# A change to a kernel

A Trainium2 kernel in Tile for eight cores. Each change is traced through the code before it is run; then its result is given, and at the end why.

## The inputs

From the reference program:

~~~python
kernel_name = 'mk_decoder_postln_d1_seqx_r8_92580d'
~~~

The reference program's inputs, by name, type and shape, before any split over the cores:

~~~text
x: bfloat16 [32, 56, 128]
ctx_1024: bfloat16 [32, 1500, 128]
L0_attn_w_qkv: bfloat16 [128, 384]
L0_attn_proj_matrix: bfloat16 [16, 8, 32]
L0_attn_w_out: bfloat16 [128, 128]
L0_attn_b_out: bfloat16 [128]
L0_xattn_Wq: bfloat16 [128, 128]
L0_xattn_bq: bfloat16 [128]
L0_xattn_Wk: bfloat16 [128, 128]
L0_xattn_bk: bfloat16 [128]
L0_xattn_Wv: bfloat16 [128, 128]
L0_xattn_bv: bfloat16 [128]
L0_xattn_Wo: bfloat16 [128, 128]
L0_xattn_bo: bfloat16 [128]
L0_ffn_W1: bfloat16 [128, 512]
L0_ffn_b1: bfloat16 [512]
L0_ffn_quantum_phases: bfloat16 [512]
L0_ffn_quantum_weights_real: bfloat16 [512]
L0_ffn_quantum_weights_imag: bfloat16 [512]
L0_ffn_W2: bfloat16 [512, 128]
L0_ffn_b2: bfloat16 [128]
~~~

## The kernel

This version passes the check below.

~~~python
import contextlib
import numpy as np
import ml_dtypes
import concourse.bass as bass
from concourse import mybir
BF = mybir.dt.bfloat16
F32 = mybir.dt.float32
ACT = mybir.ActivationFunctionType
ALU = mybir.AluOpType
ENG = mybir.EngineType
NQ = 56
NB = 4
KC = 125
NC = 12
EPS = 1e-5
MAGIC = 12582912.0
TWO_PI = float(2.0 * np.pi)
SCALE = float(1.0 / np.sqrt(8.0))
def input_shard_spec():
    core = ("core_a", "core_b", "hbm")
    return {"x": (core, None, None), "ctx_1024": (core, None, None)}
def _constants():
    p = np.arange(128)[:, None]
    ident = np.eye(128)
    kvmask = (p // 32 == (np.arange(32)[None] // 8)).astype(np.float32)
    pmask = (p // 8 == np.arange(16)[None]).astype(np.float32)
    eps = np.float32(1e-8)
    parts = []
    for _ in range(3):
        h = np.float32(ml_dtypes.bfloat16(eps))
        parts.append(h)
        eps = np.float32(eps - h)
    zep = np.zeros((128, 32))
    zep[0:3] = np.array(parts)[:, None]
    return np.concatenate([ident, kvmask, pmask, zep], 1).astype(ml_dtypes.bfloat16)
def kernel(tc, ins, outs):
    nc = tc.nc
    out = outs[0]
    x, ctx = ins["x"], ins["ctx_1024"]
    ca = nc.inline_tensor(_constants(), name="masks")
    with contextlib.ExitStack() as es:
        one = es.enter_context(tc.tile_pool(name="one", bufs=1))
        wk = es.enter_context(tc.tile_pool(name="wk", bufs=3))
        pp = es.enter_context(tc.tile_pool(name="pp", bufs=5))
        ps_o = es.enter_context(tc.tile_pool(name="ps_o", bufs=1, space=bass.MemoryType.PSUM))
        ps_m = es.enter_context(tc.tile_pool(name="ps_m", bufs=3, space=bass.MemoryType.PSUM))
        head = es.enter_context(contextlib.ExitStack())
        ps_h = head.enter_context(tc.tile_pool(name="ps_h", bufs=4, space=bass.MemoryType.PSUM))
        es.enter_context(tc.manual_schedule(engines={ENG.PE, ENG.Activation, ENG.DVE, ENG.Pool, ENG.SP}))
        tiles = []
        def mtile(shape, dtype, tag, name):
            tiles.append(name)
            return ps_m.tile(shape, dtype, tag=tag, name=name)
        def mm(o, l, r, start=True, stop=True, **kw):
            return nc.tensor.matmul(o, l, r, start=start, stop=stop, skip_group_check=True, **kw)
        def mmc(o, l, r, start=True, stop=True):
            m = l.shape[-1]
            for j in range(0, m, 32):
                e = min(j + 32, m)
                mm(o[j:e], l[:, j:e], r, start, stop)
        def vcopy(o, i):
            return nc.vector.tensor_copy(out=o, in_=i)
        def acopy(o, i):
            return nc.scalar.copy(out=o, in_=i)
        def flat(t):
            return t.rearrange("p a b -> p (a b)")
        xt = one.tile([128, 2, 128], BF, name="xt")
        nc.vector.memset(xt[:], 0.0)
        xv = x.rearrange("(a b) n d -> b n a d", b=2)
        csa = one.tile([128, 208], BF, name="csa")
        ident, kvmask, pmask = csa[:, 0:128], csa[:, 128:160], csa[:, 160:176]
        zep = csa[:, 176:208]
        wqkv = one.tile([128, 384], BF, name="wqkv")
        proj = one.tile([128, 32], BF, name="proj")
        wraw = one.tile([128, 4, 128], BF, name="wraw")
        wkraw = wraw[:, 3, :]
        wout = one.tile([128, 128], BF, name="wout")
        w1 = one.tile([128, 512], BF, name="w1")
        w2 = one.tile([128, 4, 128], BF, name="w2")
        rows = one.tile([32, 128], BF, name="rows")
        brow = one.tile([128, 3, 128], BF, name="brow")
        b1row = one.tile([128, 512], BF, name="b1row")
        nc.vector.memset(rows[:], 0.0)
        nc.vector.memset(brow[:], 0.0)
        KEY = [0, 0, 0, 4]
        cT = [one.tile([128, 1504], BF, name=f"cT{b}") for b in range(NB)]
        wT = one.tile([128, 3, 128], BF, name="wT")
        wvT, wqT, woT = (wT[:, i, :] for i in range(3))
        wkh = one.tile([128, 16, 128], BF, name="wkh")
        vv = [one.tile([128, NC, 8, 32], BF, name=f"vv{b}") for b in range(NB)]
        va = [one.tile([128, 4, 64], BF, name=f"va{b}") for b in range(NB)]
        def rows_of(b):
            return slice(64 * (b % 2), 64 * (b % 2) + NQ)
        crows = ctx.rearrange("b k d -> (b k) d")
        def load_ctx(b, lo, hi):
            r = 1500 * b - KEY[b]
            nc.sync.dma_start_transpose(out=cT[b][:, lo:hi], in_=crows[r + lo:r + hi])
        def load_w(e, i, n):
            e.dma_start(out=wraw[:, i, :], in_=ins["L0_xattn_" + n][:, :])
        nc.scalar.preload_act_table_set("natural_log_exp_and_others")
        nc.sync.dma_start(out=csa[:], in_=ca[:, :])
        nc.sync.dma_start(out=xt[0:NQ], in_=xv[0])
        nc.sync.dma_start(out=xt[64:64 + NQ], in_=xv[1])
        nc.gpsimd.dma_start(out=proj[:], in_=ins["L0_attn_proj_matrix"].rearrange("h d f -> (h d) f"))
        nc.sync.dma_start(out=wqkv[:], in_=ins["L0_attn_w_qkv"][:, :])
        load_w(nc.gpsimd, 3, "Wk")
        load_w(nc.gpsimd, 0, "Wv")
        load_w(nc.gpsimd, 1, "Wq")
        nc.gpsimd.dma_start(out=brow[0:1, 0, :], in_=ins["L0_attn_b_out"][None, :])
        nc.gpsimd.dma_start(out=rows[0:1, :], in_=ins["L0_xattn_bq"][None, :])
        load_ctx(0, 0, 752)
        load_ctx(0, 752, 1504)
        nc.sync.dma_start(out=wout[:], in_=ins["L0_attn_w_out"][:, :])
        nc.sync.dma_start(out=rows[1:2, :], in_=ins["L0_xattn_bv"][None, :])
        for i, n in enumerate(("quantum_phases", "quantum_weights_real", "quantum_weights_imag")):
            nc.sync.dma_start(out=rows[4 + 4 * i:8 + 4 * i, :], in_=ins["L0_ffn_" + n].rearrange("(c p) -> c p", p=128))
        load_ctx(1, 0, 1504)
        load_w(nc.sync, 2, "Wo")
        load_ctx(2, 0, 1504)
        load_ctx(3, 0, 1504)
        nc.sync.dma_start(out=brow[0:1, 1, :], in_=ins["L0_xattn_bo"][None, :])
        nc.sync.dma_start(out=brow[0:1, 2, :], in_=ins["L0_ffn_b2"][None, :])
        nc.gpsimd.memset(vv[0][:, :, :, 16:32], 1.0)
        for g in range(4):
            hs = slice(4 * g, 4 * g + 4)
            nc.gpsimd.tensor_tensor(out=wkh[:, hs], in0=wkraw.unsqueeze(1).broadcast_to([128, 4, 128]),
                                    in1=pmask[:, hs].unsqueeze(2).broadcast_to([128, 4, 128]), op=ALU.mult)
        for b in range(1, 4):
            nc.gpsimd.memset(vv[b][:, :, :, 16:32], 1.0)
        for b in (2, 3):
            nc.gpsimd.memset(va[b][:], 0.0)
            nc.gpsimd.memset(va[b][rows_of(b), :, 32:64], 1.0)
        nc.gpsimd.memset(b1row[:], 0.0)
        mhalf = one.tile([128, 1], F32, name="mhalf")
        nc.vector.memset(mhalf[:], -0.5)
        epsc = one.tile([128, 1], F32, name="epsc")
        nc.vector.memset(epsc[:], EPS)
        ones = one.tile([128, 128], BF, name="ones")
        nc.vector.memset(ones[:], 1.0)
        for b in range(2):
            nc.vector.memset(va[b][:], 0.0)
            nc.vector.memset(va[b][rows_of(b), :, 32:64], 1.0)
        x1b = one.tile([128, 2, 128], BF, name="x1b")
        x2b = one.tile([128, 2, 128], BF, name="x2b")
        x2T = one.tile([128, 2, 128], BF, name="x2T")
        frac = one.tile([128, 2, 4, 128], F32, name="frac")
        ob = one.tile([128, 2, 128], BF, name="ob")
        mine = one.tile([128, 2, 128], BF, name="mine")
        last = one.tile([128, 128], BF, name="last")
        got = one.tile([128, 8, 256], BF, name="got")
        gotl = one.tile([128, 8, 128], BF, name="gotl")
        nc.vector.memset(x1b[:], 0.0)
        pbd = one.tile([128, 16, 32], BF, name="pbd")
        vecs = one.tile([128, 32], F32, name="vecs")
        qbd = [one.tile([128, 16, NQ], BF, name=f"qbd{b}") for b in range(NB)]
        def rstd_of(mv, sl, on_act, name):
            rs = wk.tile([128, 1], F32, tag="rs", name="rs" + name)
            if on_act:
                nc.scalar.activation(out=rs[sl], in_=mv[sl, 1:2], func=ACT.Ln, bias=epsc[sl])
                nc.scalar.activation(out=rs[sl], in_=rs[sl], func=ACT.Exp, scale=-0.5)
            else:
                nc.gpsimd.tensor_scalar(out=rs[sl], in0=mv[sl, 1:2], scalar1=EPS, scalar2=None, op0=ALU.add)
                nc.gpsimd.tensor_tensor(out=rs[sl], in0=rs[sl], in1=mhalf[sl], op=ALU.pow)
            return rs
        def stats(r, sl, name):
            st = wk.tile([128, 6], F32, tag="st", name="st" + name)
            mv = wk.tile([128, 2], F32, tag="mv", name="mv" + name)
            nc.vector.bn_stats(out=st[sl], in_=r)
            nc.vector.bn_aggr(out=mv[sl], in_=st[sl])
            return mv
        def normed(o, py, sl, mv, rs):
            nc.vector.tensor_scalar(out=o, in0=py, scalar1=mv[sl, 0:1], scalar2=rs[sl], op0=ALU.subtract, op1=ALU.mult)
        def transpose(o, i, col):
            k, m = i.shape[0], i.shape[-1]
            idn = ident[0:k, 0:k] if k == 128 or i.base_partition() == 0 else ident[64:64 + k, 64:64 + k]
            if not col:
                return nc.tensor.transpose(o, i, idn)
            for j in range(0, m, 32):
                e = min(j + 32, m)
                nc.tensor.transpose(o[j:e], i[:, j:e], idn)
        def query(b, pq2, first, tile, tag):
            qs = wk.tile([128, NQ], BF, tag="qs", name="qs")
            nc.vector.tensor_scalar(out=qs[:], in0=pq2, scalar1=vecs[:, 0:1], scalar2=None, op0=ALU.add)
            if not first:
                yield 70, 200, 0
            for u in range(2):
                pg = tile([128, 8, NQ], F32, tag=tag, name="pg")
                for h in range(8):
                    (mm if first else mmc)(pg[:, h, :], wkh[:, 8 * u + h, :], qs[:])
                (acopy if first and u else vcopy)(qbd[b][:, 8 * u:8 * u + 8], pg[:])
                if not first or u:
                    yield 240, 540, 0
        qf = [one.tile([128, 4, 128], BF, name=f"qf{a}") for a in range(2)]
        kfs = [None, None]
        def features(a, first):
            t_ = (lambda o, i: nc.tensor.transpose(o, i, ident)) if first else (lambda o, i: transpose(o, i, True))
            m_ = mm if first else mmc
            tile, tag = (ps_h.tile, "h") if first else (mtile, "m")
            px = tile([128, 128], BF, tag=tag, name="px")
            t_(px[:], xt[:, a, :])
            xT = wk.tile([128, 128], BF, tag="xT", name="xT")
            vcopy(xT[:], px[:])
            yield 70, 150, 0
            pq = tile([128, 2, 128], F32, tag=tag, name="pq")
            m_(pq[:, 0, :], wqkv[:, 128:256], xT[:])
            m_(pq[:, 1, :], wqkv[:, 0:128], xT[:])
            pv = tile([128, 128], F32, tag=tag, name="pv")
            m_(pv[:], xT[:], wqkv[:, 256:384])
            kqT = wk.tile([128, 2, 128], BF, tag="kqT", name="kqT")
            cp = acopy if first else vcopy
            cp(kqT[:], pq[:])
            for b in (2 * a, 2 * a + 1):
                s = rows_of(b)
                cp(va[b][s, :, 0:32], pv[s].rearrange("p (c j) -> p c j", c=4))
            yield 200, 750, 0
            ke = wk.tile([128, 512], BF, tag="ke", name="ke")
            kr = wk.tile([128, 512], BF, tag="kr", name="kr")
            qe = wk.tile([128, 4, 128], BF, tag="qe", name="qe")
            if first:
                pk = [ps_h.tile([128, 256], F32, tag="h", name="pk") for i in range(2)]
                for i in range(2):
                    mm(pk[i][:], kqT[:, 0, :], flat(pbd[:, 8 * i:8 * i + 8, :]))
            else:
                pk = tile([128, 512], F32, tag=tag, name="pk")
                m_(pk[:], kqT[:, 0, :], flat(pbd[:]))
                nc.scalar.activation(out=ke[:], in_=pk[:], func=ACT.Exp)
                yield 260, 0, 1500
                nc.vector.tensor_scalar(out=ke[:], in0=ke[:], scalar1=1.0, scalar2=None, op0=ALU.min)
                nc.vector.scalar_tensor_tensor(out=kr[:], in0=pk[:], scalar=1.0, in1=ke[:], op0=ALU.add, op1=ALU.max)
            pf = tile([128, 4, 128], F32, tag=tag, name="pf")
            for c in range(4):
                m_(pf[:, c, :], flat(pbd[:, 4 * c:4 * c + 4, :]), kqT[:, 1, :])
            if first:
                for i in range(2):
                    ci, cj = slice(256 * i, 256 * i + 256), slice(256 - 256 * i, 512 - 256 * i)
                    nc.scalar.activation(out=ke[:, ci], in_=pk[i][:], func=ACT.Exp)
                    nc.vector.tensor_scalar(out=kr[:, cj], in0=pk[1 - i][:], scalar1=0.0, scalar2=None, op0=ALU.max)
                nc.vector.tensor_scalar(out=ke[:], in0=ke[:], scalar1=1.0, scalar2=None, op0=ALU.min)
            nc.scalar.activation(out=qe[:], in_=pf[:], func=ACT.Exp)
            kfs[a] = (ke, kr) if first else (kr,)
            yield 270, 950, 600
            nc.vector.tensor_scalar(out=qe[:], in0=qe[:], scalar1=1.0, scalar2=None, op0=ALU.min)
            for w in ((slice(0, 64), slice(64, 128)) if first else (slice(0, 128),)):
                nc.vector.scalar_tensor_tensor(out=qf[a][:, :, w], in0=pf[:, :, w], scalar=1.0, in1=qe[:, :, w],
                                               op0=ALU.add, op1=ALU.max)
                yield 0, 950, 0
        def attend(b, first):
            a, h, sl = b // 2, 64 * (b % 2), rows_of(b)
            w = sl
            tile, tag = (ps_h.tile, "h") if first else (mtile, "m")
            m_ = mm if first else mmc
            pkv = tile([128, 8, 32], F32, tag=tag, name="pkv")
            for c in range(4):
                for i, f in enumerate(kfs[a]):
                    m_(flat(pkv[:, 2 * c:2 * c + 2, :]), f[:, 128 * c:128 * c + 128], va[b][:, c, :],
                       i == 0 and (not first or c == 0), i == len(kfs[a]) - 1)
            km = wk.tile([128, 8, 32], BF, tag="kvm", name="kvm")
            nc.vector.tensor_tensor(out=km[:], in0=pkv[:], in1=kvmask.unsqueeze(1).broadcast_to([128, 8, 32]),
                                    op=ALU.mult)
            yield 140, 340, 0
            pa = tile([128, 2, NQ], F32, tag=tag, name="pa")
            for c in range(4):
                mm(pa[32 * c:32 * c + 32, 1, :], zep, ones[:, 0:NQ], True, False)
            for t in (1, 0):
                for c in range(4):
                    mm(pa[32 * c:32 * c + 32, t, :], km[:, 2 * c + t, :], qf[a][:, c, w], False, True)
            zr = wk.tile([128, NQ], F32, tag="zr", name="zr")
            nc.vector.reciprocal(out=zr[:], in_=pa[:, 1, :])
            aT = wk.tile([128, NQ], BF, tag="aT", name="aT")
            nc.vector.tensor_tensor(out=aT[:], in0=pa[:, 0, :], in1=zr[:], op=ALU.mult)
            if first:
                py = tile([128, 128], F32, tag=tag, name="py")
                m_(py[sl], ones[:, 0:NQ], brow[:, 0, :], True, False)
                m_(py[sl], ident[:, sl], xt[:, a, :], False, False)
            yield 110, 680, 0
            if not first:
                py = tile([128, 128], F32, tag=tag, name="py")
                m_(py[sl], ones[:, 0:NQ], brow[:, 0, :], True, False)
                m_(py[sl], ident[:, sl], xt[:, a, :], False, False)
            m_(py[sl], aT[:], wout[:], False, True)
            mv = stats(py[sl], sl, "a")
            rs = rstd_of(mv, sl, first, "a")
            if not first:
                yield 210, 400, 850
            normed(x1b[sl, a, :], py[sl], sl, mv, rs)
            yield 0, 320, 0
            pt = tile([128, 128], BF, tag=tag, name="pt")
            if first:
                nc.tensor.transpose(pt[:, sl], x1b[sl, a, :], ident[sl, sl])
            else:
                transpose(pt[:], x1b[:, a, :], True)
            x1T = wk.tile([128, NQ], BF, tag="x1T", name="x1T")
            vcopy(x1T[:], pt[:, sl])
            yield 70, 100, 0
            pq2 = tile([128, NQ], F32, tag=tag, name="pq2")
            m_(pq2[:], wqT, x1T[:])
            yield from query(b, pq2[:], first, tile, tag)
        def keys(b, c):
            return cT[b][:, KEY[b] + KC * c:KEY[b] + KC * c + KC]
        def values(b, first):
            for g in range(3):
                p = (ps_h.tile if first else mtile)([128, 4, 128], F32, tag="h" if first else "m", name="pvv")
                for c in range(4):
                    (mm if first else mmc)(p[:KC, c, :], keys(b, 4 * g + c), wvT)
                (acopy if first else vcopy)(vv[b][:KC, 4 * g:4 * g + 4, :, 0:16],
                                            p[:KC].rearrange("k c (g d) -> k c g d", d=16))
                yield 270, 600, 0
        turnb = one.tile([128, 4, NQ], F32, name="turnb")
        def after(b, po, last):
            a, h, sl = b // 2, 64 * (b % 2), rows_of(b)
            col = not last
            oc = wk.tile([128, 4, NQ], BF, tag="oc", name="oc")
            vcopy(flat(oc[:]), po[:])
            yield 0, 350, 0
            pot = mtile([128, 4, 4, 32], BF, tag="m", name="pot")
            for i in range(4):
                transpose(pot[sl, 2 * (i % 2) + i // 2].rearrange("p a b -> p (a b)"), oc[:, i, :], col)
            rec = wk.tile([128, 4, 4], F32, tag="rec", name="rec")
            nc.vector.reciprocal(out=rec[sl], in_=pot[sl, :, :, 16])
            o5 = ob[sl, a, :].rearrange("p (r j s d) -> p r j s d", r=2, j=4, s=2)
            for s in range(2):
                nc.vector.tensor_tensor(out=o5[:, :, :, s, :], in0=pot[sl, 2 * s:2 * s + 2, :, 8 * s:8 * s + 8],
                                        in1=rec[sl, 2 * s:2 * s + 2].unsqueeze(3).broadcast_to([NQ, 2, 4, 8]), op=ALU.mult)
            yield 270, 700, 0
            pt = mtile([128, 128], BF, tag="m", name="pto")
            if last:
                nc.tensor.transpose(pt[:, sl], ob[sl, a, :], ident[sl, sl])
            else:
                transpose(pt[:], ob[:, a, :], True)
            oT = wk.tile([128, NQ], BF, tag="oT", name="oT")
            nc.vector.tensor_scalar(out=oT[:], in0=pt[:, sl], scalar1=vecs[:, 1:2], scalar2=None, op0=ALU.add)
            yield 70, 200, 0
            py = mtile([128, 128], F32, tag="m", name="pyx")
            m_ = mmc if col else mm
            m_(py[sl], ones[:, 0:NQ], brow[:, 1, :], True, False)
            m_(py[sl], ident[:, sl], x1b[:, a, :], False, False)
            m_(py[sl], oT[:], woT, False, True)
            mv = stats(py[sl], sl, "b")
            rs = rstd_of(mv, sl, False, "b")
            yield 210, 400, 850
            normed(x2b[sl, a, :], py[sl], sl, mv, rs)
            yield 0, 320, 0
            pt = mtile([128, 128], BF, tag="m", name="ptx")
            if last:
                nc.tensor.transpose(pt[:, sl], x2b[sl, a, :], ident[sl, sl])
            else:
                transpose(pt[:], x2b[:, a, :], True)
            vcopy(x2T[:, a, sl], pt[:, sl])
            yield 70, 100, 0
            ph = mtile([128, 4, NQ], F32, tag="m", name="ph")
            for c in range(4):
                cs = slice(128 * c, 128 * c + 128)
                m_(ph[:, c, :], b1row[:, cs], ones[:, 0:NQ], True, False)
                m_(ph[:, c, :], w1[:, cs], x2T[:, a, sl], False, True)
            t = wk.tile([128, 4, NQ], F32, tag="t", name="t")
            n = wk.tile([128, 4, NQ], F32, tag="n", name="n")
            e = nc.vector if last else nc.gpsimd
            nc.vector.scalar_tensor_tensor(out=t[:], in0=ph[:], scalar=0.1 / TWO_PI, in1=turnb[:], op0=ALU.mult, op1=ALU.add)
            e.tensor_scalar(out=n[:], in0=t[:], scalar1=MAGIC, scalar2=MAGIC, op0=ALU.add, op1=ALU.subtract)
            e.tensor_tensor(out=frac[:, a, :, sl], in0=t[:], in1=n[:], op=ALU.subtract)
            yield 260, 350, 0
        turn = one.tile([128, 4], F32, name="turn")
        tmp = one.tile([128, 4], F32, name="tmp")
        sc = one.tile([128, 2, 4], F32, name="sc")
        def phases():
            p = nc.gpsimd
            p.tensor_scalar(out=turn[:], in0=vecs[:, 4:8], scalar1=1.0 / TWO_PI, scalar2=None, op0=ALU.mult)
            p.tensor_scalar(out=tmp[:], in0=turn[:], scalar1=MAGIC, scalar2=MAGIC, op0=ALU.add, op1=ALU.subtract)
            p.tensor_tensor(out=sc[:, 0, :], in0=turn[:], in1=tmp[:], op=ALU.subtract)
            p.tensor_scalar(out=sc[:, 1, :], in0=sc[:, 0, :], scalar1=0.25, scalar2=None, op0=ALU.add)
            p.tensor_copy(out=turnb[:], in_=sc[:, 0, :].unsqueeze(2).broadcast_to([128, 4, NQ]))
            p.tensor_scalar(out=tmp[:], in0=sc[:, 1, :], scalar1=MAGIC, scalar2=MAGIC, op0=ALU.add, op1=ALU.subtract)
            p.tensor_tensor(out=sc[:, 1, :], in0=sc[:, 1, :], in1=tmp[:], op=ALU.subtract)
        def load_vecs():
            pv = mtile([128, 32], BF, tag="m", name="pvec")
            nc.tensor.transpose(pv[:], rows[:], ident[0:32, 0:32])
            vcopy(vecs[:], pv[:])
        f0, s0, s1 = features(0, True), attend(0, True), attend(1, False)
        v0 = values(0, True)
        next(f0)
        for i in range(2):
            hs = slice(8 * i, 8 * i + 8)
            nc.vector.tensor_tensor(
                out=pbd[:, hs], in0=proj[:].unsqueeze(1).broadcast_to([128, 8, 32]),
                in1=pmask[:, hs].unsqueeze(2).broadcast_to([128, 8, 32]), op=ALU.mult)
        next(f0)
        next(f0)
        next(f0)
        next(s0)
        next(f0)
        pw = mtile([128, 2, 128], BF, tag="m", name="pw")
        for i in range(2):
            nc.tensor.transpose(pw[:, i, :], wraw[:, i, :], ident)
        acopy(wT[:, 0:2], pw[:])
        next(v0)
        next(s0)
        next(v0)
        load_vecs()
        next(s0)
        next(v0)
        next(s1)
        next(s0)
        next(s0)
        pw = mtile([128, 128], BF, tag="m", name="pwo")
        nc.tensor.transpose(pw[:], wraw[:, 2, :], ident)
        vcopy(woT, pw[:])
        phases()
        head.close()
        main = es.enter_context(contextlib.ExitStack())
        ps_s = main.enter_context(tc.tile_pool(name="ps_s", bufs=2, space=bass.MemoryType.PSUM, reuse_waits="tile"))
        STEP, OWN = 830, 580
        side = []
        clock = {"pe": 0, "dve": 0, "next": 0}
        freed = [0] * 3
        def add(deadline, g, ready=0, first=True):
            side.append([deadline, g, ready, first])
            side.sort(key=lambda e: (not e[3], e[0]))
        def part(e):
            took = len(tiles)
            try:
                p, d, late = next(e[1])
            except StopIteration:
                side.remove(e)
                return
            clock["pe"] += p
            clock["dve"] = max(clock["dve"], clock["pe"] + 250) + d if d else clock["dve"]
            e[2] = max(clock["dve"] if d else 0, clock["pe"] + 250) + 150 + late
            for _ in range(len(tiles) - took):
                freed.append(e[2] + (400 if late else 0))
        def step(i):
            clock["next"] = max(clock["pe"] - 100, clock["next"]) + STEP
            clock["pe"] = max(clock["pe"], clock["next"] - STEP) + OWN
            end = clock["next"]
            while clock["pe"] < end:
                able = [e for e in side if e[2] <= clock["pe"]]
                if not able or freed[-3] > clock["pe"]:
                    break
                part(able[0])
        def finish(deadline):
            while any(e[0] <= deadline for e in side):
                first = min((e for e in side if e[0] <= deadline), key=lambda e: e[2])
                clock["pe"] = max(clock["pe"], first[2])
                part(first)
        def both(f, *gs):
            yield from f
            for d, g in gs:
                add(d, g, clock["dve"])
        nc.gpsimd.dma_start(out=b1row[0:1, :], in_=ins["L0_ffn_b1"][None, :])
        nc.gpsimd.dma_start(out=w1[:], in_=ins["L0_ffn_W1"][:, :])
        nc.gpsimd.dma_start(out=w2[:], in_=ins["L0_ffn_W2"].rearrange("(c p) d -> p c d", p=128))
        def clears():
            for t in (ob, x2b):
                nc.vector.memset(t[:], 0.0)
                yield 0, 150, 0
            for h in (NQ, 64 + NQ):
                nc.vector.memset(x2T[:, :, h:h + 8], 0.0)
                nc.vector.memset(frac[:, :, :, h:h + 8], 0.0)
                yield 0, 200, 0
            for t in (mine, last):
                nc.vector.memset(t[:], 0.0)
                yield 0, 150, 0
        add(12, clears(), 0, False)
        add(12, s1)
        add(11.5, values(1, False), 0, False)
        add(22, both(features(1, False), (24, attend(2, False)), (36, attend(3, False))))
        add(23, values(2, False), 0, False)
        add(35, values(3, False), 0, False)
        pend = []
        cur = [None]
        def flush():
            b, c, pt_ = pend.pop(0)
            if c == 0:
                cur[0] = ps_o.tile([128, 224], F32, tag="o", name=f"po{b}")
            po = cur[0]
            for r in range(2):
                for j in range(4):
                    g = 4 * r + j
                    mm(po[32 * j:32 * j + 32, 112 * r:112 * r + 112], vv[b][:KC, c, g, :], pt_[:KC, 112 * g:112 * g + 112],
                       c == 0 and r == 0, c == NC - 1)
            if c == NC - 1 and b < NB - 1:
                g = after(b, po, False)
                next(g)
                add(12 * b + 36, g, clock["dve"])
        for b in range(NB):
            finish(12 * b)
            for c in range(NC):
                s = ps_s.tile([128, 2, 512], F32, tag="s", name="s")
                pb = pp.tile([128, 896], BF, tag="p", name="p")
                for u in range(2):
                    mmc(s[:KC, u, 0:448], keys(b, c), flat(qbd[b][:, 8 * u:8 * u + 8]))
                nc.scalar.activation(out=pb[:KC].rearrange("p (u k) -> p u k", u=2), in_=s[:KC, :, 0:448],
                                     func=ACT.Exp, scale=SCALE)
                pend.append((b, c, pb))
                if len(pend) > 2:
                    flush()
                step(12 * b + c)
        while pend:
            flush()
        finish(1000)
        main.close()
        cc = es.enter_context(tc.collective(replica_groups=[list(range(8))], shared_outs=[got[:], gotl[:]], sems=2))
        ps_t = es.enter_context(tc.tile_pool(name="ps_t", bufs=4, space=bass.MemoryType.PSUM, reuse_waits="tile"))
        sn = one.tile([128, 2, 4], F32, name="sn")
        av = one.tile([128, 4], F32, name="av")
        dA = one.tile([128, 4, 128], BF, name="dA")
        sb = one.tile([128, 2, 4, 128], BF, name="sb")
        wr, wi = vecs[:, 8:12], vecs[:, 12:16]
        def amplitudes():
            p = nc.gpsimd
            nc.scalar.activation(out=sn[:], in_=sc[:], func=ACT.Sin, scale=TWO_PI)
            p.tensor_tensor(out=av[:], in0=sn[:, 1, :], in1=wr, op=ALU.mult)
            p.tensor_tensor(out=tmp[:], in0=sn[:, 0, :], in1=wi, op=ALU.mult)
            p.tensor_tensor(out=av[:], in0=av[:], in1=tmp[:], op=ALU.add)
            p.tensor_tensor(out=av[:], in0=av[:], in1=wi, op=ALU.mult)
            p.tensor_scalar(out=av[:], in0=av[:], scalar1=0.1, scalar2=None, op0=ALU.mult)
        def sines(a, w):
            nc.scalar.activation(out=sb[:, a, :, w], in_=frac[:, a, :, w], func=ACT.Sin, scale=TWO_PI)
        def ffn(a, w, o):
            n = w.stop - w.start
            pz = ps_t.tile([128, 4, n], F32, tag="t", name="pz")
            for c in range(4):
                cs = slice(128 * c, 128 * c + 128)
                mm(pz[:, c, :], b1row[:, cs], ones[:, 0:n], c == 0, False)
                mm(pz[:, c, :], w1[:, cs], x2T[:, a, w], False, False)
            for c in range(4):
                mm(pz[:, c, :], dA[:, c, :], sb[:, a, c, w], False, True)
            ab = wk.tile([128, 4, 128], BF, tag="ab", name="ab")
            nc.scalar.activation(out=ab[:, :, 0:n], in_=pz[:], func=ACT.Relu)
            yield
            py = mtile([128, 128], F32, tag="m", name="pyf")
            mm(py[w], ones[:, 0:n], brow[:, 2, :], True, False)
            mm(py[w], ident[:, w], x2b[:, a, :], False, False)
            for c in range(4):
                mm(py[w], ab[:, c, 0:n], w2[:, c, :], False, c == 3)
            mv = stats(py[w], w, "c")
            rs = rstd_of(mv, w, False, "c")
            yield
            normed(o, py[w], w, mv, rs)
            yield
        def send(o, i, sem):
            inc = cc.remote_dma_broadcast_einops(o, i, remote_sem=sem, repeat="R p f -> S p R f")
            cc.wait_inc(sem, inc, acquire=[o])
        ov = out.rearrange("(r a b) n d -> b a n r d", a=2, b=2)
        def store(b, i):
            nc.sync.dma_start(out=ov[b % 2, b // 2], in_=i)
        g3 = after(3, cur[0], True)
        f0, f2 = ffn(0, slice(0, 128), mine[:, 0, :]), ffn(1, slice(0, 64), mine[0:64, 1, :])
        f3 = ffn(1, slice(64, 128), last[64:128, :])
        next(g3)
        amplitudes()
        sines(0, slice(0, 128))
        sines(1, slice(0, 64))
        next(g3)
        for c in range(4):
            nc.scalar.activation(out=dA[:, c, :], in_=ident, func=ACT.Copy, scale=av[:, c:c + 1])
        next(g3)
        next(g3)
        next(f0)
        next(f2)
        next(g3)
        next(g3)
        next(g3)
        sines(1, slice(64, 128))
        next(f0)
        next(f2)
        next(f3)
        next(f0)
        next(f2)
        send(got[:], flat(mine[:]), cc.sems[0])
        next(f3)
        for b in range(3):
            store(b, got[rows_of(b), :, 128 * (b // 2):128 * (b // 2) + 128])
        next(f3)
        send(gotl[:], last[:], cc.sems[1])
        store(3, gotl[rows_of(3)])
~~~

## The check

Each version is built for the chip and then run in the instruction-level simulator with its race detector on. The run must end, and the outputs must be finite and agree with the reference within bounds. A version can fail by a data race, a semaphore race, a deadlock, NaN or inf, wrong values, a read of memory that it has not written, or a refusal by the build. The simulator fills memory that was never written with NaN and refuses most reads of bytes that still belong to an earlier tile. Tile gives a tile its slot at its first write; tiles of one tag take their slots in the order in which the code first writes them, while other ready work may be reordered; a deadlock over slots is found when the kernel is built.

## Change 1, to the kernel above

~~~diff
--- before.py
+++ after.py
@@ -84,9 +84,11 @@
         nc.vector.memset(brow[:], 0.0)
         KEY = [0, 0, 0, 4]
         cT = [one.tile([128, 1504], BF, name=f"cT{b}") for b in range(NB)]
-        wT = one.tile([128, 3, 128], BF, name="wT")
-        wvT, wqT, woT = (wT[:, i, :] for i in range(3))
+        wT = one.tile([128, 2, 128], BF, name="wT")
+        wvT, woT = (wT[:, i, :] for i in range(2))
         wkh = one.tile([128, 16, 128], BF, name="wkh")
+        wqk = one.tile([128, 16, 128], BF, name="wqk")
+        bqb = one.tile([128, NQ], BF, name="bqb")
         vv = [one.tile([128, NC, 8, 32], BF, name=f"vv{b}") for b in range(NB)]
         va = [one.tile([128, 4, 64], BF, name=f"va{b}") for b in range(NB)]
         def rows_of(b):
@@ -120,12 +122,11 @@
         load_ctx(3, 0, 1504)
         nc.sync.dma_start(out=brow[0:1, 1, :], in_=ins["L0_xattn_bo"][None, :])
         nc.sync.dma_start(out=brow[0:1, 2, :], in_=ins["L0_ffn_b2"][None, :])
-        nc.gpsimd.memset(vv[0][:, :, :, 16:32], 1.0)
         for g in range(4):
             hs = slice(4 * g, 4 * g + 4)
             nc.gpsimd.tensor_tensor(out=wkh[:, hs], in0=wkraw.unsqueeze(1).broadcast_to([128, 4, 128]),
                                     in1=pmask[:, hs].unsqueeze(2).broadcast_to([128, 4, 128]), op=ALU.mult)
-        for b in range(1, 4):
+        for b in range(4):
             nc.gpsimd.memset(vv[b][:, :, :, 16:32], 1.0)
         for b in (2, 3):
             nc.gpsimd.memset(va[b][:], 0.0)
@@ -178,18 +179,19 @@
             for j in range(0, m, 32):
                 e = min(j + 32, m)
                 nc.tensor.transpose(o[j:e], i[:, j:e], idn)
-        def query(b, pq2, first, tile, tag):
-            qs = wk.tile([128, NQ], BF, tag="qs", name="qs")
-            nc.vector.tensor_scalar(out=qs[:], in0=pq2, scalar1=vecs[:, 0:1], scalar2=None, op0=ALU.add)
-            if not first:
-                yield 70, 200, 0
+        def query(b, first, tile, tag):
+            m_ = mm if first else mmc
+            pg = []
             for u in range(2):
-                pg = tile([128, 8, NQ], F32, tag=tag, name="pg")
+                pg.append(tile([128, 8, NQ], F32, tag=tag, name="pg"))
                 for h in range(8):
-                    (mm if first else mmc)(pg[:, h, :], wkh[:, 8 * u + h, :], qs[:])
-                (acopy if first and u else vcopy)(qbd[b][:, 8 * u:8 * u + 8], pg[:])
-                if not first or u:
-                    yield 240, 540, 0
+                    m_(pg[u][:, h, :], wkh[:, 8 * u + h, :], bqb[:], h == 0, False)
+            x1T = yield
+            for u in range(2):
+                for h in range(8):
+                    m_(pg[u][:, h, :], wqk[:, 8 * u + h, :], x1T, False, True)
+                (acopy if first and u else vcopy)(qbd[b][:, 8 * u:8 * u + 8], pg[u][:])
+                yield
         qf = [one.tile([128, 4, 128], BF, name=f"qf{a}") for a in range(2)]
         kfs = [None, None]
         def features(a, first):
@@ -284,6 +286,9 @@
                 yield 210, 400, 850
             normed(x1b[sl, a, :], py[sl], sl, mv, rs)
             yield 0, 320, 0
+            q = query(b, first, tile, tag)
+            if first:
+                next(q)
             pt = tile([128, 128], BF, tag=tag, name="pt")
             if first:
                 nc.tensor.transpose(pt[:, sl], x1b[sl, a, :], ident[sl, sl])
@@ -292,9 +297,14 @@
             x1T = wk.tile([128, NQ], BF, tag="x1T", name="x1T")
             vcopy(x1T[:], pt[:, sl])
             yield 70, 100, 0
-            pq2 = tile([128, NQ], F32, tag=tag, name="pq2")
-            m_(pq2[:], wqT, x1T[:])
-            yield from query(b, pq2[:], first, tile, tag)
+            if not first:
+                next(q)
+                yield 460, 0, 0
+            q.send(x1T[:])
+            if not first:
+                yield 230, 540, 0
+            next(q)
+            yield 230, 540, 0
         def keys(b, c):
             return cT[b][:, KEY[b] + KC * c:KEY[b] + KC * c + KC]
         def values(b, first):
@@ -375,32 +385,50 @@
             pv = mtile([128, 32], BF, tag="m", name="pvec")
             nc.tensor.transpose(pv[:], rows[:], ident[0:32, 0:32])
             vcopy(vecs[:], pv[:])
+        WARM = [20, 0, 0, 0, 0]
+        junk = ps_o.tile([128, 224], F32, tag="o", name="junk")
+        def warm(n):
+            for _ in range(n):
+                mm(junk[:, 0:64], ones[:], ones[:, 0:64])
+        def products(g):
+            p = ps_h.tile([128, 4, 128], F32, tag="h", name="pqk")
+            mm(flat(p[:]), wraw[:, 1, :], flat(wkh[:, 4 * g:4 * g + 4]))
+            acopy(wqk[:, 4 * g:4 * g + 4], p[:])
         f0, s0, s1 = features(0, True), attend(0, True), attend(1, False)
         v0 = values(0, True)
+        warm(WARM[0])
         next(f0)
         for i in range(2):
             hs = slice(8 * i, 8 * i + 8)
             nc.vector.tensor_tensor(
                 out=pbd[:, hs], in0=proj[:].unsqueeze(1).broadcast_to([128, 8, 32]),
                 in1=pmask[:, hs].unsqueeze(2).broadcast_to([128, 8, 32]), op=ALU.mult)
-        next(f0)
-        next(f0)
+        warm(WARM[1])
+        next(f0)
+        warm(WARM[2])
+        next(f0)
+        warm(WARM[3])
+        pw = mtile([128, 128], BF, tag="m", name="pw")
+        nc.tensor.transpose(pw[:], wraw[:, 0, :], ident)
         next(f0)
         next(s0)
         next(f0)
-        pw = mtile([128, 2, 128], BF, tag="m", name="pw")
-        for i in range(2):
-            nc.tensor.transpose(pw[:, i, :], wraw[:, i, :], ident)
-        acopy(wT[:, 0:2], pw[:])
-        next(v0)
+        acopy(wvT, pw[:])
+        warm(WARM[4])
         next(s0)
+        products(0)
+        products(1)
         next(v0)
         load_vecs()
+        vcopy(bqb[:], vecs[:, 0:1].broadcast_to([128, NQ]))
         next(s0)
+        products(2)
+        products(3)
         next(v0)
         next(s1)
         next(s0)
         next(s0)
+        next(v0)
         pw = mtile([128, 128], BF, tag="m", name="pwo")
         nc.tensor.transpose(pw[:], wraw[:, 2, :], ident)
         vcopy(woT, pw[:])
~~~

### Trace

1. The diff, hunk by hunk.
 - `wT` shrinks to two slices (`wvT`, `woT`). New SBUF tiles are `wqk` (4096 bytes per partition) and `bqb` (112 bytes).
 - The `vv[0]` memset moves behind the `wkh` products on Pool.
 - `query` becomes a generator that opens two `pg` banks with a bias matmul, receives `x1T`, then adds `wqk` products.
 - `attend` creates `q`, starts it before `pt` (first) or after `x1T` (not first), and replaces `pq2`.
 - The head gains `warm` (a `junk` tile of tag "o"), `products` (tag "h") and `bqb`, and reorders `pw` and the third `next(v0)`.

2. Is the algebra unchanged? Before, `pq2` = Wq·x1T (lhsT is the transposed Wq), then `wkh[h]`.T·(pq2+bq). `products` computes `wraw[:, 1, :]`.T·wkh, so `wqk[h]`.T·x1T = wkh.T·Wq·x1T. The bias term is `wkh[h]`.T·`bqb`, with `bqb` the broadcast of `vecs[:, 0:1]`. The sums match apart from bf16 rounding, and no reader of `wqT` remains.

3. Are the accumulation flags right? `h == 0` starts and the other heads write with start False. By the Trainium skill (PSUM) `first_mm` clears bits over the bank on the quadrants written, and later writes overwrite where bits are clear. With `mmc` each 32-column piece of h=0 clears its own quadrant. A `pg` holds 8·56·4 = 1792 bytes, one bank. The `wqk` matmuls then add. This closes.

4. Writers before readers in the head. `ones` is memset before `warm`. `products(0..3)` fill all 16 slices before `q.send`, and `vcopy(bqb...)` stands before the `next(s0)` that calls `next(q)`. `acopy(wvT, pw[:])` stands before the first `next(v0)`. `vv[0]` columns 16:32 are set long before `flush`. `junk` frees tag "o" after its last matmul, before `po0`.

5. Tag "h", four slots. `pf` is read by f0's fifth next, and `py` is held from s0's second next to its third, with only `pqk`, `pvv` and similar passing tiles between. On s0's fourth next `pg`, `pg`, `pt` take three slots; the fifth releases both `pg`. The generator protocol fits: `next(q)`, `q.send`, `next(q)`, each ending at a `yield`. The head closes.

6. Tag "m", three slots, in the main loop. The non-first path now holds two `pg` together: `next(q)` then `yield 460, 0, 0`, with the copies only in later parts. Previously `pq2`, then each `pg`, was taken and copied in its own part. Can two other "m" tiles be held when an `attend` opens both? `py` of `attend` and `pyx` of `after` each stay held across `yield 210, 400, 850` until `normed`, so two such tiles would do it. The printed clock decides, so it is run by hand.

7. Steps 0 to 11 (pe / dve in ns). Step 0: s1 `pa`, f1 `px`, v1; pe 1030, dve 2370. Step 2: s1 `py`, f1 `pq`,`pv`; pe 2750. Step 5: s1 normed, f1 `pk`; pe 5150. Step 6: s1 `pt`, v1; pe 6070. Step 9: pe 8210, s1 opens `pg`,`pg` while `pk` is held: three slots, full but legal. Step 10: send, which copies pg0. Step 11: f1 releases `pk` and takes `pf`; pe 10330, dve 11530. `finish(12)` runs the clears, v1 and s1's last part; with `pg1` and `pf` held v1 finds the third slot. It ends at pe 15420, dve 15270.
 In step 9 the earlier code also takes a tile while older `pk` is held, so a new tile must be able to take any free slot.

8. Steps 12 to 17. Step 12: f1's last `qf` part, v2; dve 17800. Then `after(0)` is added with deadline 36. Step 13: v3. Step 14: f1 ends and `attend(2)` (24) and `attend(3)` (36) are added at 18400. Step 15: attend(2) `pkv`, after(0) `pot`. Step 16: attend(2) `pa`, attend(3) `pkv`. Step 17: after(0) `pto`; dve 21080.

9. Steps 18 to 21. Step 18: attend(2) takes `py` (ready 22840, freed 23240); attend(3) `pa`. Step 19, pe 21880: after(0) takes `pyx` (ready 23920, freed 24320). Step 20: `freed[-3]` is 23240 against 22670, break. Step 21, pe 23470: attend(2) `normed` gives back its `py`; attend(3) takes its `py` (ready 25440, freed 25840); v2's second part passes. Held now: after(0)'s `pyx` and attend(3)'s `py`.

10. Steps 22 and 23. Step 22, pe 24530: attend(2) is first in order and takes `pt`, copies `x1T`, ready 25290. Then `freed[-3]` is 25840 > 24600, so the loop breaks before after(0)'s `normed`. Step 23, pe 25260: 25840 again breaks. Neither `normed` has been issued.

11. `finish(24)` takes only entries with `e[0] <= 24`: v2 (23) and attend(2) (24). v2's last tile passes through the one free slot. attend(2) then runs `next(q)`: `pg[0]` takes the one free slot and `pg[1]` finds none, because `pyx` and attend(3)'s `py` fill the others.

12. Can either be released in time? Their last reader is `normed` on DVE, owned by entries with deadline 36, so it is issued after `finish(24)`. Before it, `finish(24)` issues attend(2)'s `q.send`, whose `vcopy` of `pg[0]` goes to DVE. That copy needs the `wqk` matmuls, which follow `pg[1]`'s bias matmuls on PE. The Trainium skill (TensorE) says matmuls start and complete in program order; DVE is strict FIFO, and `manual_schedule` lists both engines, so emission order is kept. PE waits for a slot, the slot for `normed`, `normed` stands behind the copy, and the copy waits for PE. The cycle is closed.

13. Does the earlier code meet the same state safely? There `pq2` needs one slot and its DVE read frees it, then each `pg` does likewise, so one free slot suffices. The added hold of two makes the difference.

14. Remaining places: the `460` charge with d=0 books both `pg` as freed 400 ns later, though they are read only in later parts, so the `freed` guard cannot see the hold; `finish` does not consult it anyway. SBUF growth is small.

15. Weighing: algebra, flags and head slots close. The slot cycle at `finish(24)` follows from fixed clock arithmetic and emission order on every run, and slot deadlocks show when the kernel is built. The forecast is a deadlock; the remaining doubt is an arithmetic slip in the hand-run clock.

Verdict before the run: it deadlocks (chance of passing: 8 in 100).

### Result

The version deadlocked.

~~~text
concourse.bass_interp.DeadlockException: Deadlock detected!
Tile pg_1419 (needed by I-1420, InstMatmult from kernel.py::55) is waiting for a slot of tag 'm' of pool 'ps_m' (bufs=3); all of that tag's slots are held by pg_1386, py_1291, pyx_1238.
If the tiles on a line above must be live at the same time, raise bufs= for their tag or give some of them another tag.
Core 0, ins I-1421, InstMatmult from kernel.py::55 deadlocked waiting for instruction I-1420, InstMatmult from kernel.py::55 to start in instruction I-1421
Core 0, ins I-1422, InstMatmult from kernel.py::55 deadlocked waiting for instruction I-1420, InstMatmult from kernel.py::55 to start in instruction I-1422
Core 0, ins I-1424, InstMatmult from kernel.py::55 deadlocked waiting for instruction I-1420, InstMatmult from concourse/kernels/
~~~

## Trying a fix

Steps 11 and 12 found this: `pg_1419` is `pg[1]` of attend(2), `pg_1386` its `pg[0]`, `py_1291` attend(3)'s and `pyx_1238` after(0)'s, filling all 3 slots of `ps_m`. The non-first `query` must hold one bank at a time; its `x1T` already exists.

~~~diff
--- before.py
+++ after.py
@@ -183,10 +183,15 @@
             m_ = mm if first else mmc
             pg = []
-            for u in range(2):
+            def begin(u):
                 pg.append(tile([128, 8, NQ], F32, tag=tag, name="pg"))
                 for h in range(8):
                     m_(pg[u][:, h, :], wkh[:, 8 * u + h, :], bqb[:], h == 0, False)
+            if first:
+                begin(0)
+                begin(1)
             x1T = yield
             for u in range(2):
+                if not first:
+                    begin(u)
                 for h in range(8):
                     m_(pg[u][:, h, :], wqk[:, 8 * u + h, :], x1T, False, True)
@@ -300,10 +305,9 @@
             if not first:
                 next(q)
-                yield 460, 0, 0
             q.send(x1T[:])
             if not first:
-                yield 230, 540, 0
+                yield 460, 540, 0
             next(q)
-            yield 230, 540, 0
+            yield 460, 540, 0
         def keys(b, c):
             return cT[b][:, KEY[b] + KC * c:KEY[b] + KC * c + KC]
~~~

With `py` and `pyx` held, the last slot serves `pg[0]`, whose `vcopy` is emitted in the same part, and then `pg[1]`. Neither copy depends on a later `normed`, so the cycle is gone. The head keeps its early bias and the `wqk` products remain. The new charges and the lost part shift the clock, so another three-way hold later is possible; wrong values are a smaller doubt. Chance of passing: 83 in 100.

The patched version passed the check.

The run confirms that opening and copying one `pg` per part removes the slot cycle and that the later schedule builds and gives right values; the patched version was not run on a chip. The patch cures the fault. It gives up the separate part in which change 1 issued the non-first bias matmuls of both banks, ahead of the `wqk` products. The new 460 charges were not tested alone. The message prints no batch, so `attend(2)`, `attend(3)` and `after(0)` rest on the trace.

## Why change 1 failed

A tile's slot comes free only after its last access (for the tiles held here, their last reader), and that access must not wait, through its operands or through its engine's order, for work that itself waits for the slot. Change 1 opened `pg[1]` while `pg[0]` was uncopied and `py` and `pyx` held the other two slots. The `normed` calls that would free these stood on DVE behind the copy of `pg[0]`, and on PE the `wqk` matmuls which that copy needs stood behind the first write of `pg[1]`. Before the change each non-first part emitted the read of its `pq2` or `pg` before another tile was opened. One free slot of tag `m` was therefore enough for these parts, also inside `finish`, which does not consult `freed`.

On a chip. The build stops while the instructions are being ordered, so no program exists and nothing reaches a chip.

The trace in hindsight. The forecast was right, by the real cause. Steps 11 and 12 decided it, with the state reached in steps 9 and 10. The message bears out the held tiles but prints no clock value and no batch, so the figures of the hand-run clock are not confirmed one by one. The pass of the patched version supports step 13: one free slot suffices when each tile is copied before the next opens.

To carry over. When a change makes a software-pipelined generator open two tiles of one tag before either is copied out, count the tiles that other generators can hold across their yields wherever that part may be issued. Here `finish` does not consult `freed`, and the guard in `step` asks for only one free slot by the estimated clock.
